# A change to a kernel

A Trainium2 kernel in raw Bass. Each change is traced through the code before it is run; then its result is given, and at the end why.

## The inputs

The reference program's inputs, by name, type and shape:

~~~text
x: float32 [2, 512, 1024]
ctx_4096: float32 [2, 1024, 1024]
L0_xattn_x1_scale: float32 [1]
L0_xattn_x1_zp: float32 [1]
L0_xattn_x2_scale: float32 [1]
L0_xattn_x2_zp: float32 [1]
L0_ffn_gate_w: float32 [1025, 3]
L0_ffn_gate_b: float32 [3]
L0_ffn_w1: float32 [3, 1024, 1024]
L0_ffn_b1: float32 [3, 1024]
L0_ffn_w2: float32 [3, 1024, 1024]
L0_ffn_b2: float32 [3, 1024]
~~~

## The kernel

This version passes the check below. Parts that the changes do not touch are left out, as marked.

~~~python
from contextlib import ExitStack
import struct
import concourse.bass as bass
from concourse import mybir
B, S, D = 2, 512, 1024
KC = 1024
P = 128
NE = 3
TOP_K = 2
VISION = int(S * 0.3)
LN_EPS = 1e-5
OFF = 1024.0
FILL = struct.unpack("f", struct.pack("I", 0x64006400))[0]
TT = S // P
KT = D // P
H = D // 2
# ... lines 17 to 43 left out
def place(order, n):
    for e, items in order.items():
        if n in items:
            return e, items.index(n) + 1
Q1T_BANK = [4, 5, 4, 5, 2, 3, 4, 4]
CONST_BANK = 7
GATE_BANK = 6
ATT_BANK = [[0, 2, 4, 6], [2, 6, 0, 2]]
COL_BANK = [6, 4]
ROW_BANK = [7, 5]
B1T_BANK = 5
HT_BANK = [[0, 0, 0, 0], [2, 4, 4, 4]]
LOGIT_BANK = 5
TURN_BANK = [0, 4]
# ... lines 58 to 62 left out
PRODUCTS = [(0, X_BANK, True, 0, 0),
            (1, Y_BANK, True, 0, 0),
            (0, X_BANK, False, 0, 1),
            (2, Z_BANK, True, 2, 1),
            (1, X_BANK, False, 2, 1),
# ... lines 68 to 76 stand in the diff
    x_v = x.rearrange("b (t p) d -> (b t) p d", p=P)
    out_v = out.rearrange("b (t p) d -> (b t) p d", p=P)
    ctx_v = ctx_in.rearrange("b (k p) n -> (b k) p n", p=P)
    w1_v = w1.rearrange("e (k p) n -> p (e k) n", p=P)
    w2_v = w2.rearrange("e (k p) n -> p (e k) n", p=P)
    b1_v = b1.rearrange("e (f p) -> (e f) p", p=P)
    with ExitStack() as st:
# ... lines 84 to 92 left out
        def sem(name):
            return st.enter_context(nc.semaphore(name))
# ... lines 95 to 101 left out
        raw = sb("raw", [P, RAW, D], F32)
        xres = sb("xres", [P, B * TT, D], F32)
        hT_hi = sb("hT_hi", [P, KT, S], F32R)
        hT_lo = sb("hT_lo", [P, KT, S], F32R)
        act_at = at[0]
        act_f = sb("act_f", [P, KT, S], F32)
        a_hi, a_lo = [], []
        for i in range(3):
            a_hi.append(sb(f"a_hi{i}", [P, TT, 2 * P], F32R))
# ... lines 111 to 117 stand in the diff
        q1T = []
        for b in range(B):
            q1T.append(sb(f"q1T{b}", [P, KT, S], F16, o)); o += KT * S * 2
        q1 = sb("q1", [P, 2, D], F16, o); o += 2 * D * 2
        q1c = q1[:].bitcast(U8).rearrange("p k (n two) -> p k n two", two=2)[:, :, :, 0]
        term_cols = sb("term_cols", [P, H], F32R, o); o += H * 4
        term_rows = sb("term_rows", [P, S], F32R, o); o += S * 4
        full_cols = sb("full_cols", [P, H], F32, o); o += H * 4
        full_rows = sb("full_rows", [P, S], F32, o); o += S * 4
        gwn = sb("gwn", [KT, P * NE], F32, o); o += P * NE * 4
        b1n = sb("b1n", [NE * KT, P], F32, o); o += P * 4
# ... lines 129 to 131 left out
        h_junk = sb("h_junk", [P, D], F32, w_slot[0])
# ... lines 133 to 137 left out
        small = sb("small", [1, 4 + 2 * NE], F32)
# ... lines 139 to 146 left out
        pick_logit = sb("pick_logit", [8, 4], F32)
# ... lines 148 to 155 left out
        h_rstd = sb("h_rstd", [P, B * TT], F32)
# ... lines 157 to 164 left out
        gbias = sb("gbias", [P, NE], F32)
        lg = sb("lg", [P, NE, TT], F32)
        ex = sb("ex", [P, NE, TT], F32)
        sc = sb("sc", [P, NE, TT], F32)
        sel = sb("sel", [P, 8, TT], F32)
# ... lines 170 to 174 left out
        dot = sb("dot", [P, NE, TT], F32)
        ps = st.enter_context(nc.psum_tensor("ps", [P, 8, 512], F32))
        x_in = [sem(f"x_in{i}") for i in range(B * TT)]
# ... lines 178 to 187 left out
        dots_done = sem("dots_done")
# ... lines 189 to 191 left out
        b2_in = sem("b2_in")
# ... lines 193 to 199 left out
        h_rstd_ready = sem("h_rstd_ready")
# ... lines 201 to 213 left out
        hT_ps = sem("hT_ps")
# ... lines 215 to 219 left out
        ratio_read = sem("ratio_read")
        logitT_ps = sem("logitT_ps")
        logitT_ready = sem("logitT_ready")
        logit_ps = sem("logit_ps")
        exp_in = sem("exp_in")
        exp_ready = sem("exp_ready")
# ... lines 226 to 246 left out
        y2_done = sem("y2_done")
        b2_used = sem("b2_used")
        out_done = [sem(f"out_done{b}") for b in range(B)]
# ... lines 250 to 264 left out
        def store_results(eng, b):
            for i in (1, 4, 5, 6):
                _, _, _, first, half = PRODUCTS[i]
                for j in range(2):
                    eng.wait_ge(y2_done, 2 * NP * (TOP_K * b + TOP_K - 1) + 2 * i + j + 1)
# ... lines 270 to 272 left out
        def _(sp):
            def load_x(i):
                sp.dma_start(xres[:, i, :], x_v[i]).then_inc(x_in[i], 16)
            def load_ctx(c):
                if c >= RAW:
                    wait_codes(sp, c - RAW)
                sp.dma_start(raw[:, c % RAW, :], ctx_v[c]).then_inc(raw_in[c % RAW], 16)
            def load_quarter(p, r, v, rows, half):
                for c in range(2):
                    slot = 2 * r + c
                    sp.dma_start(raw[:, slot, :].rearrange("p (k n) -> p k n", k=2),
                                 v[:, bass.ds(rows + 2 * c, 2), half * H:(half + 1) * H]
                                 ).then_inc(raw_in[slot], 16)
            def load_w1(p, q, e):
                if p == 0:
                    for slot in (2 * q, 2 * q + 1):
                        wait_codes(sp, RAW + slot)
                else:
                    last = (7, 8, 9, 10)[q]
                    sp.wait_ge(w_lo_ready, 2 * (QUARTERS * (p - 1) + last) + 2)
                load_quarter(p, q, w1_v, e * KT + 4 * (q % 2), q // 2)
            def load_w2(p, q, e):
# ... lines 295 to 300 stand in the diff
            load_x(3)
            load_ctx(0)
            load_ctx(1)
# ... lines 304 to 321 left out
            sp.dma_start(gate_rows[:], gate_w[0:D, :].rearrange("(a d) e -> a (d e)", a=1).to_broadcast([P, D * NE])
                         ).then_inc(rows_in, 16)
            for p in range(PAIRS):
                sp.wait_ge(sel_ready, p + 1)
# ... lines 326 to 340 stand in the diff
            for b in range(B):
                sp.wait_ge(out_done[b], 16 * 2 * TT)
        @block.gpsimd
        def _(pool):
            G = nc.gpsimd
            steps = [0]
            def then(ins):
                steps[0] += 1
                ins.then_inc(pool_step, 1)
                pool.wait_ge(pool_step, steps[0])
# ... lines 351 to 365 left out
            def x_rstd(i, n):
                cols = slice(i, i + n)
# ... lines 368 to 371 left out
            def h_power(i):
                col = slice(i, i + 1)
                pool.wait_ge(h_stats_ready, i + 1)
                then(G.tensor_scalar(h_var[:, col], mvh[:, col, 1], LN_EPS, None, ALU.add))
                then(G.tensor_tensor(h_rstd[:, col], h_var[:, col], neg_half[:, 0:1], ALU.pow))
            def h_offset(i):
                col = slice(i, i + 1)
                G.tensor_scalar(h_shift[:, col], mvh[:, i, 0:1], h_rstd[:, col], -1.0, ALU.mult, ALU.mult
                                ).then_inc(h_rstd_ready, 1)
# ... lines 381 to 383 left out
            def quant_ctx(c):
# ... lines 385 to 387 left out
                G.tensor_scalar(ctxc[c // KT][:, c % KT, :], raw[:, c % RAW, :], inv2, qp[:, 3:4],
                                ALU.mult, ALU.add).then_inc(ctx_quant["pool"], 1)
            def quant_x(i):
# ... lines 391 to 394 left out
                G.tensor_scalar(q1c[:, i % 2, :], xres[:, i, :], q1_scale[:, i:i + 1], q1_bias[:, i:i + 1],
                                ALU.mult, ALU.add).then_inc(q1_ready["pool"], 1)
            def second_h_tile(t):
                i = TT + t
                if t == 0:
                    pool.wait_ge(b2_used, TOP_K * TT)
                else:
                    pool.wait_ge(hT_ps, i)
                pool.wait_ge(h_rstd_ready, i + 1)
                G.tensor_scalar(b2row[:], xres[:, i, :], h_rstd[:, i:i + 1], h_shift[:, i:i + 1],
                                ALU.mult, ALU.add).then_inc(h_ready["pool"], 1)
            def h_tile(t):
                if t >= 2:
                    pool.wait_ge(hT_ps, t - 1)
                pool.wait_ge(h_rstd_ready, t + 1)
                G.tensor_scalar(hbuf[:, t % 2, :], xres[:, t, :], h_rstd[:, t:t + 1], h_shift[:, t:t + 1],
                                ALU.mult, ALU.add).then_inc(h_ready["pool"], 1)
# ... lines 412 to 428 left out
            h_power(0)
            h_offset(0)
# ... lines 431 to 433 left out
            h_power(1)
            h_offset(1)
            h_tile(1)
            h_power(2)
            h_offset(2)
            h_tile(2)
            h_power(3)
            h_offset(3)
# ... lines 442 to 450 stand in the diff
                                accum_op=ALU.add).then_inc(done, 16)
            def t3_sum(p):
                for slot in (2, 3, 4, 5):
# ... lines 454 to 460 left out
                pool.wait_ge(t2_in, 32 * p + 32)
                pool.wait_ge(w_lo_ready, 2 * (QUARTERS * p + 5) + 2)
                add_regions(10, 6, t4_in)
# ... lines 464 to 469 stand in the diff
            second_h_tile(1)
            t4_sum(1)
            second_h_tile(2)
            second_h_tile(3)
            for p in range(TOP_K, PAIRS):
# ... lines 475 to 478 left out
        def _(act):
# ... lines 480 to 493 left out
            def h_tile(t):
                if t >= 2:
                    act.wait_ge(hT_ps, t - 1)
                act.wait_ge(h_rstd_ready, t + 1)
# ... lines 498 to 528 left out
            def sum_h(b, t):
                i = b * TT + t
                act.wait_ge(h_rstd_ready, i + 1)
                if i:
                    act.wait_ge(abs_ready, i)
                if i == TT:
                    act.wait_ge(y2_done, 2 * NP - 2)
                junk = ps[:, Z_BANK:Z_BANK + 2, :].rearrange("p a n -> p (a n)") if b else h_junk[:]
                nc.scalar.activation(junk, xres[:, i, :], ACT.Abs,
                                     bias=h_shift[:, i:i + 1], scale=h_rstd[:, i:i + 1],
                                     accum_out=absum[:, i:i + 1]).then_inc(abs_ready, 1)
            def split_h(b, t):
                i = b * TT + t
                act.wait_ge(hT_ps, i + 1)
                if b:
                    act.wait_ge(g1_done, TOP_K * KT)
                for c in range(2):
                    nc.scalar.activation(hT_hi[:, 4 * c:4 * c + 4, t * P:(t + 1) * P],
                                         ps[:, HT_BANK[b][t] + c, :].rearrange("p (k s) -> p k s", k=4),
                                         ACT.Copy).then_inc(hT_hi_ready, 1)
# ... lines 549 to 562 stand in the diff
                    act.wait_ge(g2_done, 2 * NP * (p - 1) + 2 * (q + 4))
                elif p == 0 and q == 0:
                    act.wait_ge(abs_ready, TT)
                elif p == 0 and q in (2, 3):
                    act.wait_ge(attn_done, B * TT)
# ... lines 568 to 571 left out
                elif q > 7:
                    act.wait_ge(g2_done, 2 * NP * p + 2 * (q - 7))
# ... lines 574 to 583 left out
                nc.scalar.activation(w_hi[n % SLOTS][:, 2 * c:2 * c + 2, :], region(q)[:, 2 * c:2 * c + 2, :],
                                     ACT.Copy).then_inc(w_hi_ready, 1)
# ... lines 586 to 588 left out
            def s1_hi(p, k):
                act.wait_ge(s1_ready, TT * p + k + 1)
                nc.scalar.activation(a_hi[2][:, k, :], act_f[:, k, 2 * P:4 * P], ACT.Copy).then_inc(s1_hi_ready, 1)
            def late_hi(p, j):
                act.wait_ge(g2_done, 2 * NP * p + 2 * (j + 1))
# ... lines 594 to 605 left out
                nc.scalar.activation(dst[:], src, ACT.Copy).then_inc(late_hi_ready, 1)
            with nc.allow_non_contiguous_dma(reason="small operands"):
                for i, a in enumerate((s1, z1, s2, z2)):
                    act.dma_start(small[:, i:i + 1], a.rearrange("(a e) -> a e", a=1)).then_inc(scales_in, 16)
                act.dma_start(small[:, 4:4 + NE], gate_w[D:D + 1, :]).then_inc(small_in, 16)
                act.dma_start(small[:, 4 + NE:4 + 2 * NE], gate_b.rearrange("(a e) -> a e", a=1)
                              ).then_inc(small_in, 16)
                act.dma_start(gwn[:], gate_w[0:D, :].rearrange("(k p) e -> k (p e)", p=P)).then_inc(small_in, 16)
# ... lines 614 to 635 left out
            sum_h(0, 2)
            quant_ctx(15)
            split_h(0, 2)
# ... lines 639 to 647 stand in the diff
            w_hi_chunk(0, 1)
            w_hi_chunk(1, 0)
            w_hi_chunk(1, 1)
            act.wait_ge(b1T_ready, 1)
            for p in range(PAIRS):
                b, s = p // TOP_K, p % TOP_K
                e = act.value_load(expert[0:1, p:p + 1], min_val=0, max_val=NE - 1)
                for ee in range(NE):
                    with act.If(e == ee):
                        nc.scalar.preload_act_table(EXPERT_ACT[ee])
                        for f in range(KT):
# ... lines 659 to 664 left out
                            nc.scalar.activation(act_f[:, f, :], ps[:, G1_BANK + f % 2, :], EXPERT_ACT[ee],
                                                 bias=bias)
                            if f == 0 and p == 0:
                                act.wait_ge(hT_ps, TT)
                            if f == TT and p == 0:
                                act.wait_ge(attn_done, B * TT)
                            nc.scalar.activation(a_hi[f // TT][:, f % TT, :], ps[:, G1_BANK + f % 2, 0:2 * P],
# ... lines 672 to 674 left out
                            if p == 0 and f == 2:
                                pass
# ... lines 677 to 683 left out
                                w_hi_quarter(QUARTERS * p + 5)
                            if p == 1 and 1 <= f <= TT:
                                sum_h(1, f - 1)
# ... lines 687 to 692 stand in the diff
                    split_h(1, 1)
                w_hi_quarter(q + 7)
# ... lines 695 to 701 stand in the diff
                late_hi(p, 3)
                if p == 1:
                    split_h(1, 3)
# ... lines 705 to 709 left out
        def _(dve):
            steps = [0]
            def then(ins):
                steps[0] += 1
                ins.then_inc(dve_step, 1)
                dve.wait_ge(dve_step, steps[0])
            V = nc.vector
            stats_order = []
            def tile_stats(i, src, mv, done):
# ... lines 719 to 721 left out
                for c in range(2):
                    last = V.bn_stats(bn[:, n, c, :], src[:, c * H:(c + 1) * H])
# ... lines 724 to 729 left out
            def h_stats(i):
                dve.wait_ge(x1_ready, i + 1)
                tile_stats(i, xres[:, i, :], mvh, h_stats_ready)
# ... lines 733 to 735 left out
            def quant_ctx(c):
# ... lines 737 to 739 left out
                V.tensor_scalar(ctxc[c // KT][:, c % KT, :], raw[:, c % RAW, :], inv2, qp[:, 3:4],
                                ALU.mult, ALU.add).then_inc(ctx_quant["dve"], 1)
            def quant_x(i):
# ... lines 743 to 746 left out
                V.tensor_scalar(q1c[:, i % 2, :], xres[:, i, :], q1_scale[:, i:i + 1], q1_bias[:, i:i + 1],
                                ALU.mult, ALU.add).then_inc(q1_ready["dve"], 1)
            def h_tile(t):
                if t >= 2:
                    dve.wait_ge(hT_ps, t - 1)
                dve.wait_ge(h_rstd_ready, t + 1)
                V.tensor_scalar(hbuf[:, t % 2, :], xres[:, t, :], h_rstd[:, t:t + 1], h_shift[:, t:t + 1],
                                ALU.mult, ALU.add).then_inc(h_ready["dve"], 1)
            def load_q1T(i):
                dve.wait_ge(q1T_ps, i + 1)
                dve.wait_ge(off1_ready, 1)
                V.tensor_scalar(q1T[i // TT][:, :, i % TT * P:(i % TT + 1) * P],
                                ps[:, Q1T_BANK[i], :].bitcast(F16).rearrange("p (k s) -> p k s", k=KT),
                                off1, None, ALU.add).then_inc(q1T_ready["dve"], 1)
            def split_row_term(b):
                dve.wait_ge(row_hi, 2 * b + 2)
                V.scalar_tensor_tensor(out=term_rows[:], in0=term_rows[:].bitcast(F32), scalar=lo_sign[:, 3:4],
                                       in1=full_rows[:], op0=ALU.mult, op1=ALU.add).then_inc(row_term_ready, 1)
            def split_col_term(b):
                dve.wait_ge(col_hi, 2 * b + 2)
                V.scalar_tensor_tensor(out=term_cols[:], in0=term_cols[:].bitcast(F32), scalar=lo_sign[:, 1:2],
                                       in1=full_cols[:], op0=ALU.mult, op1=ALU.add).then_inc(col_term_ready, 1)
            def attn_add(b, t):
                i = b * TT + t
                dve.wait_ge(attn_done, i + 1)
                for c in range(2):
                    xt = xres[:, i, c * H:(c + 1) * H]
                    last = V.scalar_tensor_tensor(out=xt, in0=ps[:, ATT_BANK[b][t] + c, :], scalar=s12, in1=xt,
                                                  op0=ALU.mult, op1=ALU.add)
                last.then_inc(x1_ready, 1)
            def h_lo(b, t):
                i = b * TT + t
                for c in range(2):
                    dve.wait_ge(hT_hi_ready, 2 * i + c + 1)
                    V.tensor_tensor(hT_lo[:, 4 * c:4 * c + 4, t * P:(t + 1) * P],
                                    ps[:, HT_BANK[b][t] + c, :].rearrange("p (k s) -> p k s", k=4),
                                    hT_hi[:, 4 * c:4 * c + 4, t * P:(t + 1) * P].bitcast(F32),
                                    ALU.subtract).then_inc(hT_lo_ready, 1)
# ... lines 785 to 789 left out
            def router_bias(b):
# ... lines 791 to 793 left out
                V.tensor_reduce(vts[:], ps[:, RATIO_BANK[b], 0:2 * TT].rearrange("p (a t) -> p a t", a=2),
                                AX.X, ALU.add).then_inc(ratio_read, 1)
                dve.wait_ge(ratio_read, b + 1)
                then(V.tensor_scalar(ratio[:, 0:1], vts[:, 0:1], 1.0 / (VISION * D), 1e-8, ALU.mult, ALU.add))
                then(V.reciprocal(ratio[:, 1:2], ratio[:, 0:1]))
                then(V.tensor_scalar(ratio[:, 2:3], vts[:, 1:2], 1.0 / ((S - VISION) * D), ratio[:, 1:2],
# ... lines 800 to 814 stand in the diff
                                       op0=ALU.subtract, op1=ALU.mult, accum_out=dot[:, e, t:t + 1]
# ... lines 816 to 854 stand in the diff
                                       op0=ALU.add, op1=ALU.mult)
                then(V.scalar_tensor_tensor(out=one(5), in0=one(3), scalar=2.0, in1=one(2),
                                            op0=ALU.mult, op1=ALU.max))
                then(V.tensor_tensor(one(6), one(4), one(5), ALU.add))
# ... lines 859 to 864 stand in the diff
                then(V.tensor_tensor(e, d, ex[:, 2, :], ALU.add))
                V.tensor_tensor(mid, mid, c, ALU.max)
                then(V.reciprocal(f, e))
                V.tensor_tensor(top, top, f, ALU.mult)
                then(V.tensor_tensor(mid, mid, f, ALU.mult))
                then(V.tensor_tensor(a, top, mid, ALU.add))
                then(V.tensor_scalar(c, a, 1e-8, None, ALU.add))
                then(V.reciprocal(a, c))
                V.tensor_tensor(gate[:, 8 * b:8 * b + 4], top, a, ALU.mult)
                then(V.tensor_tensor(gate[:, 8 * b + 4:8 * b + 8], mid, a, ALU.mult))
                then(V.tensor_scalar(minus_gate[:, 8 * b:8 * b + 8], gate[:, 8 * b:8 * b + 8], -1.0, None, ALU.mult))
            def w_lo_chunk(n, c):
                dve.wait_ge(w_hi_ready, 2 * n + c + 1)
                V.tensor_tensor(w_lo[n % SLOTS][:, 2 * c:2 * c + 2, :], region(n % QUARTERS)[:, 2 * c:2 * c + 2, :],
                                w_hi[n % SLOTS][:, 2 * c:2 * c + 2, :].bitcast(F32), ALU.subtract
                                ).then_inc(w_lo_ready, 1)
            def w_lo_quarter(n):
                for c in range(2):
                    w_lo_chunk(n, c)
            def t1_sum(p):
                dve.wait_ge(t4_in, 32 * p + 32)
                dve.wait_ge(w_lo_ready, 2 * (QUARTERS * p + 6) + 2)
                V.tensor_tensor(region(7), region(6), region(9), ALU.subtract).then_inc(t1_ready, 1)
            def a_lo_block(p, f):
                V.tensor_tensor(a_lo[f // TT][:, f % TT, :], act_f[:, f, 0:2 * P],
                                a_hi[f // TT][:, f % TT, :].bitcast(F32), ALU.subtract).then_inc(a_lo_ready, 1)
            def s3_sum(p, k):
                dve.wait_ge(a_lo_ready, KT * p + k + 1)
                V.tensor_tensor(act_f[:, k, 0:2 * P], act_f[:, k, 0:2 * P], act_f[:, k, 2 * P:4 * P],
                                ALU.subtract).then_inc(s3_ready, 1)
            def s1_sum(p, k):
                dve.wait_ge(s3_ready, TT * p + k + 1)
                V.tensor_tensor(act_f[:, k, 2 * P:4 * P], act_f[:, TT + k, 2 * P:4 * P], act_f[:, k, 2 * P:4 * P],
                                ALU.subtract).then_inc(s1_ready, 1)
            def s1_lo(p, k):
                dve.wait_ge(s1_hi_ready, TT * p + k + 1)
                V.tensor_tensor(a_lo[2][:, k, :], act_f[:, k, 2 * P:4 * P], a_hi[2][:, k, :].bitcast(F32),
                                ALU.subtract).then_inc(s1_lo_ready, 1)
            def s2_sum(p, k):
                dve.wait_ge(s1_lo_ready, TT * p + k + 1)
                V.scalar_tensor_tensor(out=act_f[:, k, 2 * P:4 * P], in0=act_f[:, TT + k, 2 * P:4 * P], scalar=-1.0,
                                       in1=act_f[:, k, 0:2 * P], op0=ALU.mult, op1=ALU.subtract
                                       ).then_inc(s2_ready, 1)
            def s4_sum(p, k):
                dve.wait_ge(s2_ready, TT * p + k + 1)
                dve.wait_ge(a_lo_ready, KT * p + TT + k + 1)
                V.scalar_tensor_tensor(out=act_f[:, TT + k, 0:2 * P], in0=act_f[:, TT + k, 0:2 * P], scalar=-1.0,
                                       in1=act_f[:, k, 2 * P:4 * P], op0=ALU.mult, op1=ALU.subtract
                                       ).then_inc(s4_ready, 1)
            def late_lo(p, j):
                slot, f, c = ((0, 0, 2 * P), (1, 0, 0), (0, TT, 0), (2, TT, 2 * P))[j]
                dve.wait_ge(late_hi_ready, 4 * p + j + 1)
                V.tensor_tensor(a_lo[slot][:], act_f[:, f:f + TT, c:c + 2 * P], a_hi[slot][:].bitcast(F32),
                                ALU.subtract).then_inc(late_lo_ready, 1)
# ... lines 919 to 925 stand in the diff
            def result(p, i):
# ... lines 927 to 934 stand in the diff
                    t = first + j
                    xt = xres[:, p // TOP_K * TT + t, half * H:(half + 1) * H]
                    signed = (gate, minus_gate)[half]
                    V.scalar_tensor_tensor(out=xt, in0=ps[:, bank + j, :], scalar=signed[:, p * TT + t:p * TT + t + 1],
                                           in1=xt, op0=ALU.mult, op1=ALU.add).then_inc(y2_done, 1)
            def x_constant():
                dve.wait_ge(scales_ps, 1)
                then(V.tensor_copy(qp[:], ps[:, CONST_BANK, 0:4]))
                V.reciprocal(inv1, qp[:, 0:1]).then_inc(inv1_ready, 1)
                dve.wait_ge(inv1_ready, 1)
            def x_offset():
                then(V.tensor_copy(code1[:, 0:1], qp[:, 1:2]))
                then(V.tensor_copy(mid1, code1[:, 0:1]))
                V.tensor_tensor(d1, mid1, qp[:, 1:2], ALU.subtract)
                V.tensor_scalar(off1, mid1, -1.0, -OFF, ALU.mult, ALU.add).then_inc(off1_ready, 1)
# ... lines 950 to 952 left out
            def q1_scales(i, n):
                cols = slice(i, i + n)
                dve.wait_ge(q1_rstd_ready, i + n)
                then(V.tensor_scalar(q1_scale[:, cols], q1_rstd[:, cols], inv1, None, ALU.mult))
                for j in range(i, i + n):
                    ins = V.scalar_tensor_tensor(out=q1_bias[:, j:j + 1], in0=mvx[:, j, 0:1],
# ... lines 959 to 961 left out
            def term_constants():
# ... lines 963 to 977 left out
                V.scalar_tensor_tensor(out=row_bias, in0=is_row, scalar=cd, in1=is_col,
                                       op0=ALU.mult, op1=ALU.add).then_inc(terms_ready, 1)
# ... lines 980 to 1012 left out
            h_stats(0)
            attn_add(0, 1)
            attn_add(0, 2)
            h_stats(1)
            attn_add(0, 3)
            h_lo(0, 0)
            h_stats(2)
            h_stats(3)
# ... lines 1021 to 1024 left out
            q1_scales(6, 2)
            quant_x(7)
            tokens_abs(0)
            h_lo(0, 3)
# ... lines 1029 to 1035 stand in the diff
            attn_add(1, 0)
            attn_add(1, 1)
            w_lo_chunk(0, 0)
            w_lo_chunk(0, 1)
# ... lines 1040 to 1053 stand in the diff
                    a_lo_block(p, f)
                    if f < TT:
                        s3_sum(p, f)
                    else:
                        s1_sum(p, k)
                        if k:
# ... lines 1060 to 1091 stand in the diff
                        w_lo_quarter(q + 5)
                    if p == 1 and f == TT:
# ... lines 1094 to 1106 stand in the diff
                    h_lo(1, 0)
                    h_lo(1, 1)
                result(p, 1)
                w_lo_quarter(q + 7)
                late_lo(p, 1)
                w_lo_quarter(q + 8)
# ... lines 1113 to 1118 left out
                w_lo_quarter(q + 9)
# ... lines 1120 to 1122 left out
                    h_lo(1, 3)
                w_lo_quarter(q + 10)
                result(p, 5)
                if p + 1 < PAIRS:
# ... lines 1127 to 1134 stand in the diff
        def _(pe):
            T = nc.tensor
            def transpose_q1(i):
                e, count = place(Q1_ORDER, i)
# ... lines 1139 to 1147 left out
                bank = ps[:, Q1T_BANK[i], :].bitcast(F16)
                for k in range(KT):
                    last = T.transpose(bank[:, k * P:(k + 1) * P], q1[:, i % 2, k * P:(k + 1) * P], ident_b[:])
                last.then_inc(q1T_ps, 1)
            waited = set()
            def wait_ctx(b, k):
                c = b * KT + k
                if c not in waited:
                    waited.add(c)
                    wait_codes(pe, c)
            def wait_attn_bank(b, t):
# ... lines 1159 to 1169 left out
                elif (b, t) == (1, 2):
                    pe.wait_ge(hT_lo_ready, 2 * TT)
                    pe.wait_ge(ratio_read, 1)
                    pe.wait_ge(exp_in, 1)
                elif (b, t) == (1, 3):
                    pe.wait_ge(x1_ready, TT + 1)
            def row_sums(b):
                for t in range(TT):
                    wait_q1T(pe, b * TT + t)
                if b:
                    pe.wait_ge(logitT_ready, 1)
                for k in range(KT):
                    for c in range(2):
                        q = 32 * (2 * c + k % 2)
                        last = T.matmul(ps[q:q + 32, ROW_BANK[b], :], ones_b[:, 0:32], q1T[b][:, k, :],
                                        start=k < 2, stop=k >= KT - 2)
                last.then_inc(rowsum_ps, 1)
            def column_sums(b, k):
                if k == 0:
                    if b:
                        wait_q1T(pe, B * TT - 1)
                    else:
                        pe.wait_ge(gw_ready, 1)
                for i in (k, k + 1):
                    wait_ctx(b, i)
                    for c in range(2):
                        q = 32 * (2 * c + i % 2)
                        last = T.matmul(ps[q:q + 32, COL_BANK[b], :], ones_b[:, 0:32],
                                        ctxq[b][:, i, c * H:(c + 1) * H], start=i < 2, stop=i >= KT - 2)
                if k == KT - 2:
                    last.then_inc(colsum_ps, 1)
# ... lines 1201 to 1208 left out
            def add_terms(b, t):
                pe.wait_ge(row_term_ready, b + 1)
                pe.wait_ge(col_term_ready, b + 1)
                for c in range(2):
                    rows = slice(64 * c, 64 * c + 64)
                    last = T.matmul(ps[:, ATT_BANK[b][t] + c, :], term_rows[rows, t * P:(t + 1) * P],
                                    term_cols[rows, :], start=False, stop=True)
                last.then_inc(attn_done, 1)
            def transpose_h(b, t):
# ... lines 1218 to 1224 left out
                for c in range(2):
# ... lines 1226 to 1229 left out
                    if i == TT:
                        pe.wait_ge(abs_ready, B * TT)
                    elif i == TT + 1:
                        pe.wait_ge(act_ready, TOP_K * KT)
                    elif i > TT + 1:
                        pe.wait_ge(hT_lo_ready, 2 * i)
                    for k in range(4):
                        last = T.transpose(ps[:, HT_BANK[b][t] + c, k * P:(k + 1) * P],
                                           h[:, (4 * c + k) * P:(4 * c + k + 1) * P], ident[:])
                last.then_inc(hT_ps, 1)
            def gate_product(b, t):
                if b == 0 and t == 0:
                    pe.wait_ge(b1T_ready, 1)
                    pe.wait_ge(gw_ready, 1)
                pe.wait_ge(hT_lo_ready, 2 * (b * TT + t) + 2)
                tok = slice(t * P, (t + 1) * P)
                n = 0
                for k in range(KT):
                    for h in (hT_hi, hT_lo):
# ... lines 1249 to 1256 stand in the diff
                    pe.wait_ge(y2_done, 2 * NP)
                else:
# ... lines 1259 to 1271 stand in the diff
                gate_rows = gwn[:].rearrange("k (p e) -> k e p", e=NE)
                for e in range(NE):
                    last = T.transpose(ps[:, GATE_BANK, 8 + KT * e:8 + KT * (e + 1)], gate_rows[:, e, :],
                                       ident[0:KT, 0:KT])
                last.then_inc(gate_ps, 1)
            def turn_bias():
                pe.wait_ge(x1_ready, 3)
                T.transpose(ps[:, B1T_BANK, 0:NE * KT], b1n[:], ident[0:NE * KT, 0:NE * KT]).then_inc(b1T_ps, 1)
            pe.wait_ge(const_ready, 7)
            pe.wait_ge(scales_in, 16 * 4)
            T.matmul(ps[:, CONST_BANK, 0:4], ones[0:1, :], small[0:1, 0:4], start=True, stop=True
# ... lines 1283 to 1342 left out
            codes_product(1, 0, 2)
            gate_product(0, 0)
            codes_product(1, 0, 3)
# ... lines 1346 to 1363 stand in the diff
            column_sums(1, 4)
            column_sums(1, 6)
            codes_product(1, 2, 0)
# ... lines 1367 to 1385 left out
            def product(p, i, j):
# ... lines 1387 to 1389 left out
                for k in range(TT):
# ... lines 1391 to 1396 left out
                    for a, v in ((a_hi, w_hi), (a_hi, w_lo), (a_lo, w_hi)):
                        last = T.matmul(ps[:, bank + j, :], a[slot][:, k, tok], v[w][:, k, :],
# ... lines 1399 to 1401 left out
                last.then_inc(g2_done, 1)
            for p in range(PAIRS):
                for f in range(KT):
# ... lines 1405 to 1409 left out
                    elif p == 0 and f == 2:
                        pass
                    elif p == 0 and f == 3:
                        pass
# ... lines 1414 to 1417 left out
                    if p == TOP_K and f == 0:
                        pe.wait_ge(hT_lo_ready, 2 * B * TT)
# ... lines 1420 to 1422 left out
                    fs = slice(f % TT * P, (f % TT + 1) * P)
                    for k in range(KT):
# ... lines 1425 to 1427 left out
                        for w, h in ((w_hi, hT_hi), (w_hi, hT_lo), (w_lo, hT_hi)):
                            last = T.matmul(ps[:, G1_BANK + f % 2, :], w[q % SLOTS][:, k % TT, fs], h[:, k, :],
                                            start=n == 0, stop=n == 3 * KT - 1)
# ... lines 1431 to 1438 stand in the diff
                        pe.wait_ge(x1_ready, TT + 3)
                    elif i == 1 and p == 1:
                        pe.wait_ge(ratio_read, B)
# ... lines 1442 to 1451 left out
                    for j in range(2):
                        read = NP * p + (-1, -6, 0, -2, 2, 3, 4)[i]
                        if read >= 0:
                            pe.wait_ge(y2_done, 2 * read + j + 1)
# ... lines 1456 to 1480 left out
~~~

## The check

Each version is built for the chip and then run in the instruction-level simulator with its race detector on. The run must end, and the outputs must be finite and agree with the reference within bounds. A version can fail by a data race, a semaphore race, a deadlock, NaN or inf, wrong values, a read of memory that it has not written, or a refusal by the build. The simulator fills memory that was never written with NaN and refuses most reads of bytes that still belong to an earlier tile. The race detector takes semaphore waits and drains, with what follows from them, as order. Queue order serves between TensorE's matmuls and transposes, except in the row-tile case below; on another engine it does not order a compute instruction's write after an earlier compute instruction's read, whatever the distance. It also counts as data races, when nothing orders them, two engines on one PSUM bank and 32-partition quadrant, reads included; two matmuls from different row tiles of one tiling mode into one bank and quadrant; and two Pool instructions in which different Q7 cores both read or both write the same 16 partitions, the cores being counted from each operand's start partition. A wait on an engine's compute instruction covers its earlier compute instructions. Most reads of SBUF or PSUM bytes last written under another tensor's name are refused, padding included.

## Change 1, to the kernel above

~~~diff
--- before.py
+++ after.py
@@ -68,9 +68,10 @@
             (0, Z_BANK, False, 0, 1),
             (2, X_BANK, False, 2, 0)]
 NP = len(PRODUCTS)
-EARLY_DOTS = 3
+DOTS_BEFORE = [NE * (TT - 1), NE * TT, NE * (2 * TT - 1)]
 SLOTS = 4
 QUARTERS = 4 + NP
+FIRST, OTHERS = slice(0, 1), slice(1, TT)
 REGION = [0, 1, 2, 3, 0, 3, 0, 0, 1, 2, 3]
 EXPERT_ACT = [ACT.Tanh, ACT.Gelu, ACT.Silu]
 def build(nc, x, ctx_in, s1, z1, s2, z2, gate_w, gate_b, w1, b1, w2, b2, out):
@@ -111,7 +112,7 @@
             a_lo.append(sb(f"a_lo{i}", [P, TT, 2 * P], F32R))
         hbuf = sb("hbuf", [P, 2, D], F32, act_at + KT * D * 2)
         b2row = sb("b2row", [P, D], F32)
-        lgT = b2row[0:8, 0:S]
+        lgT = b2row[0:8, 0:P]
         ctxq = [sb(f"ctxq{b}", [P, KT, D], F16, act_at + b * (KT * D * 2 + 2 * D * 4)) for b in range(B)]
         ctxc = [ctxq[b][:].bitcast(U8).rearrange("p k (n two) -> p k n two", two=2)[:, :, :, 0] for b in range(B)]
         o = w_slot[1]
@@ -295,6 +296,12 @@
                 sp.wait_ge(w_lo_ready, 2 * (QUARTERS * p + q) + 2)
                 block_row, half = ((0, 0), (0, 1), (1, 1), (1, 0))[q]
                 load_quarter(p, q, w2_v, e * KT + 4 * block_row, half)
+            def load_b2(p, e):
+                if p:
+                    sp.wait_ge(b2_used, TT * p)
+                if p == TOP_K:
+                    sp.wait_ge(hT_ps, B * TT)
+                sp.dma_start(b2row[:], b2[bass.ds(e, 1), :].to_broadcast([P, D])).then_inc(b2_in, 16)
             load_x(0)
             load_x(1)
             load_x(2)
@@ -326,15 +333,14 @@
                 e = sp.value_load(expert[0:1, p:p + 1], min_val=0, max_val=NE - 1)
                 load_w1(p, 0, e)
                 load_w1(p, 1, e)
-                if p:
-                    sp.wait_ge(b2_used, TT * p)
-                if p == TOP_K:
-                    sp.wait_ge(hT_ps, B * TT)
-                sp.dma_start(b2row[:], b2[bass.ds(e, 1), :].to_broadcast([P, D])).then_inc(b2_in, 16)
+                if p % TOP_K == 0:
+                    load_b2(p, e)
                 load_w1(p, 2, e)
                 load_w1(p, 3, e)
                 for q in range(4):
                     load_w2(p, q, e)
+                if p % TOP_K:
+                    load_b2(p, e)
                 if p == TOP_K:
                     store_results(sp, 0)
             store_results(sp, 1)
@@ -442,9 +448,6 @@
             h_tile(3)
             x_rstd(6, 2)
             quant_x(6)
-            for t in range(TT):
-                h_power(TT + t)
-                h_offset(TT + t)
             def add_regions(into, other, done):
                 for c in range(2):
                     G.dma_start(region(into)[:, 2 * c:2 * c + 2, :], region(other)[:, 2 * c:2 * c + 2, :],
@@ -464,6 +467,9 @@
             t3_sum(0)
             t2_sum(0)
             t4_sum(0)
+            for t in range(TT):
+                h_power(TT + t)
+                h_offset(TT + t)
             t3_sum(1)
             second_h_tile(0)
             t2_sum(1)
@@ -549,14 +555,12 @@
             def load_bias():
                 act.wait_ge(b1T_ps, 1)
                 nc.scalar.activation(b1T[:], ps[:, B1T_BANK, 0:NE * KT], ACT.Copy).then_inc(b1T_ready, 1)
-            def gate_logits(b):
-                act.wait_ge(logitT_ps, b + 1)
-                if b:
-                    act.wait_ge(logit_ps, b)
-                nc.scalar.activation(lgT, ps[0:8, LOGIT_BANK, :], ACT.Copy).then_inc(logitT_ready, 1)
-            def gate_exp(b):
-                act.wait_ge(exp_in, b + 1)
-                nc.scalar.activation(ex[:], lg[:], ACT.Exp).then_inc(exp_ready, 1)
+            def gate_logits():
+                act.wait_ge(logitT_ps, 1)
+                nc.scalar.activation(lgT, ps[0:8, LOGIT_BANK, 0:P], ACT.Copy).then_inc(logitT_ready, 1)
+            def gate_exp(b, cols, n):
+                act.wait_ge(exp_in, n)
+                nc.scalar.activation(ex[:, :, cols], lg[:, :, cols], ACT.Exp).then_inc(exp_ready, 1)
             def w_hi_chunk(n, c):
                 p, q = n // QUARTERS, n % QUARTERS
                 if p > 0 and q < 4:
@@ -639,9 +643,9 @@
             quant_ctx(14)
             sum_h(0, 3)
             split_h(0, 3)
-            gate_logits(0)
+            gate_logits()
             load_q1T(7)
-            gate_exp(0)
+            gate_exp(0, FIRST, 1)
             row_term(1)
             col_term(1)
             w_hi_chunk(0, 0)
@@ -687,6 +691,8 @@
                 q = QUARTERS * p
                 s1_hi(p, 3)
                 w_hi_quarter(q + 6)
+                if s == 0:
+                    gate_exp(b, OTHERS, 2 + 2 * b)
                 late_hi(p, 0)
                 if p == 1:
                     split_h(1, 0)
@@ -695,7 +701,7 @@
                 late_hi(p, 1)
                 w_hi_quarter(q + 8)
                 if p == 1:
-                    gate_exp(1)
+                    gate_exp(1, FIRST, 3)
                     split_h(1, 2)
                 late_hi(p, 2)
                 w_hi_quarter(q + 9)
@@ -800,15 +806,15 @@
                                      ALU.mult, ALU.mult))
                 then(V.scalar_tensor_tensor(out=gbias[:], in0=gw_last, scalar=ratio[:, 2:3], in1=gb,
                                             op0=ALU.mult, op1=ALU.add))
-            def gate_dot(n):
-                t, e = n // NE, n % NE
-                i = TT + t
+            def gate_dot(b, t, e):
+                i = b * TT + t
+                n = NE * (i - 1) + e
                 dve.wait_ge(h_stats_ready, i + 1)
                 dve.wait_ge(rows_in, 16)
                 if n:
                     dve.wait_ge(dots_done, n)
-                if n == EARLY_DOTS:
-                    dve.wait_ge(y2_done, 2 * NP)
+                if n in DOTS_BEFORE:
+                    dve.wait_ge(y2_done, 2 * NP * (DOTS_BEFORE.index(n) + 1))
                 V.scalar_tensor_tensor(out=ps[:, X_BANK:X_BANK + 2, :].rearrange("p a n -> p (a n)"),
                                        in0=xres[:, i, :], scalar=mvh[:, i, 0:1],
                                        in1=gate_rows[:].rearrange("p (d e) -> p e d", e=NE)[:, e, :],
@@ -816,39 +822,43 @@
                                        ).then_inc(dots_done, 1)
             def turned_scores():
                 dve.wait_ge(logit_ps, 1)
-                lps = ps[:, TURN_BANK[0], 0:4 * TT].rearrange("p (t e) -> p e t", e=4)
+                lps = ps[:, TURN_BANK[0], 0:4]
                 for e in range(NE):
-                    last = V.tensor_scalar(sc[:, e, :], lps[:, e, :], gbias[:, e:e + 1], None, ALU.add)
+                    last = V.tensor_scalar(sc[:, e, FIRST], lps[:, e:e + 1], gbias[:, e:e + 1], None, ALU.add)
                 then(last)
-            def dot_scores():
-                dve.wait_ge(dots_done, NE * TT)
-                dve.wait_ge(h_rstd_ready, B * TT)
+            def dot_scores(b, cols):
+                first, end = b * TT + cols.start, b * TT + cols.stop
+                dve.wait_ge(dots_done, NE * (end - 1))
+                dve.wait_ge(h_rstd_ready, end)
                 for e in range(NE):
-                    last = V.tensor_tensor(dot[:, e, :], dot[:, e, :], h_rstd[:, TT:B * TT], ALU.mult)
+                    last = V.tensor_tensor(dot[:, e, cols], dot[:, e, cols], h_rstd[:, first:end], ALU.mult)
                 then(last)
                 for e in range(NE):
-                    last = V.tensor_scalar(sc[:, e, :], dot[:, e, :], gbias[:, e:e + 1], None, ALU.add)
+                    last = V.tensor_scalar(sc[:, e, cols], dot[:, e, cols], gbias[:, e:e + 1], None, ALU.add)
                 then(last)
-            def score_steps():
-                top, a = sel[:, 0, :], sel[:, 3, :]
-                then(V.tensor_tensor(a, sc[:, 0, :], sc[:, 1, :], ALU.max))
-                then(V.tensor_tensor(top, a, sc[:, 2, :], ALU.max))
+            def score_steps(cols):
+                top, a = sel[:, 0, cols], sel[:, 3, cols]
+                then(V.tensor_tensor(a, sc[:, 0, cols], sc[:, 1, cols], ALU.max))
+                then(V.tensor_tensor(top, a, sc[:, 2, cols], ALU.max))
                 for e in range(NE):
-                    last = V.tensor_tensor(lg[:, e, :], sc[:, e, :], top, ALU.subtract)
+                    last = V.tensor_tensor(lg[:, e, cols], sc[:, e, cols], top, ALU.subtract)
                 last.then_inc(exp_in, 1)
+            def rank(cols, n):
+                top, low, mid, a, c = (sel[:, i, cols] for i in range(5))
+                dve.wait_ge(exp_ready, n)
+                V.tensor_tensor(a, ex[:, 0, cols], ex[:, 1, cols], ALU.max)
+                then(V.tensor_tensor(c, ex[:, 0, cols], ex[:, 1, cols], ALU.min))
+                V.tensor_tensor(low, c, ex[:, 2, cols], ALU.min)
+                then(V.tensor_tensor(top, a, ex[:, 2, cols], ALU.max))
             def choose_experts(b):
-                top, low, mid, a, c = (sel[:, i, :] for i in range(5))
-                dve.wait_ge(exp_ready, b + 1)
-                V.tensor_tensor(a, ex[:, 0, :], ex[:, 1, :], ALU.max)
-                then(V.tensor_tensor(c, ex[:, 0, :], ex[:, 1, :], ALU.min))
-                V.tensor_tensor(low, c, ex[:, 2, :], ALU.min)
-                then(V.tensor_tensor(top, a, ex[:, 2, :], ALU.max))
+                rank(FIRST, 2 * b + 1)
+                top, low = sel[0:1, 0, FIRST], sel[0:1, 1, FIRST]
                 one = lambda i: pick[0:1, i:i + 1]
                 e0 = lambda e: ex[0:1, e, 0:1]
-                V.tensor_tensor(one(0), e0(0), top[0:1, 0:1], ALU.is_lt)
-                V.tensor_tensor(one(1), e0(1), top[0:1, 0:1], ALU.is_lt)
-                V.tensor_tensor(one(2), e0(1), low[0:1, 0:1], ALU.is_le)
-                then(V.tensor_tensor(one(3), e0(2), low[0:1, 0:1], ALU.is_le))
+                V.tensor_tensor(one(0), e0(0), top, ALU.is_lt)
+                V.tensor_tensor(one(1), e0(1), top, ALU.is_lt)
+                V.tensor_tensor(one(2), e0(1), low, ALU.is_le)
+                then(V.tensor_tensor(one(3), e0(2), low, ALU.is_le))
                 V.scalar_tensor_tensor(out=expert[0:1, 2 * b:2 * b + 1], in0=one(1), scalar=1.0, in1=one(0),
                                        op0=ALU.add, op1=ALU.mult).then_inc(sel_ready, 1)
                 V.scalar_tensor_tensor(out=one(4), in0=one(1), scalar=1.0, in1=one(0),
@@ -859,6 +869,7 @@
                 V.tensor_scalar(expert[0:1, 2 * b + 1:2 * b + 2], one(6), -1.0, 3.0, ALU.mult, ALU.add
                                 ).then_inc(sel_ready, 1)
             def gate_values(b):
+                rank(OTHERS, 2 * b + 2)
                 top, _, mid, a, c, d, e, f = (sel[:, i, :] for i in range(8))
                 V.tensor_tensor(mid, a, ex[:, 2, :], ALU.min)
                 then(V.tensor_tensor(d, ex[:, 0, :], ex[:, 1, :], ALU.add))
@@ -919,7 +930,8 @@
             def bias_add(p, t):
                 if t == 0:
                     dve.wait_ge(b2_in, 16 * p + 16)
-                    dve.wait_ge(y2_done, 2 * NP * p)
+                    dve.wait_ge(y2_done, 2 * NP * (p // TOP_K * TOP_K + 1))
+                    dve.wait_ge(b2_used, TT * p)
                 xt = xres[:, p // TOP_K * TT + t, :]
                 V.scalar_tensor_tensor(out=xt, in0=b2row[:], scalar=gate[:, p * TT + t:p * TT + t + 1],
                                        in1=xt, op0=ALU.mult, op1=ALU.add).then_inc(b2_used, 1)
@@ -927,8 +939,10 @@
                 _, bank, _, first, half = PRODUCTS[i]
                 for j in range(2):
                     n = 2 * NP * p + 2 * i + j
-                    if i == 0:
+                    if i == 0 and p % TOP_K:
                         dve.wait_ge(b2_used, TT * p + TT)
+                    elif i == 0:
+                        dve.wait_ge(dots_done, NE * (TT * (p // TOP_K + 1) - 1))
                     elif i in (1, 4, 5):
                         dve.wait_ge(y2_done, n + 1 - 2 * {1: 1, 4: 1, 5: 3}[i])
                     dve.wait_ge(g2_done, n + 1)
@@ -1029,7 +1043,7 @@
             load_q1T(6)
             router_bias(0)
             turned_scores()
-            score_steps()
+            score_steps(FIRST)
             choose_experts(0)
             split_row_term(1)
             split_col_term(1)
@@ -1040,14 +1054,10 @@
             w_lo_chunk(1, 0)
             w_lo_chunk(1, 1)
             attn_add(1, 2)
-            gate_values(0)
             attn_add(1, 3)
             h_stats(4)
             for p in range(PAIRS):
                 q = QUARTERS * p
-                if p == 1:
-                    gate_dot(3)
-                    gate_dot(4)
                 for f in range(KT):
                     k = f - TT
                     dve.wait_ge(act_ready, p * KT + f + 1)
@@ -1060,32 +1070,40 @@
                             s1_lo(p, k - 1)
                             s2_sum(p, k - 1)
                             s4_sum(p, k - 1)
-                    if f == 0:
-                        if p > 0:
-                            w_lo_quarter(q + 3)
-                        else:
-                            pass
+                    if f == 0 and p > 0:
+                        w_lo_quarter(q + 3)
                     elif f == 2 and p == 0:
                         w_lo_quarter(2)
                         w_lo_quarter(3)
-                    if f < TT:
-                        bias_add(p, f)
-                    if p == 0 and f == 0:
-                        h_stats(5)
-                        h_stats(6)
-                    elif p == 0 and f == 1:
-                        h_stats(7)
-                        gate_dot(0)
-                    elif p == 0 and f == 2:
-                        gate_dot(1)
-                        gate_dot(2)
-                    elif p == 1 and f in (0, 1):
-                        gate_dot(5 + f)
-                    elif p == 1 and f == 2:
-                        gate_dot(7)
-                        gate_dot(8)
-                    elif p == 1 and f in (3, 4, 5):
-                        gate_dot(6 + f)
+                    if p == 0:
+                        if f == 0:
+                            gate_dot(0, 1, 0)
+                            gate_dot(0, 1, 1)
+                        elif f == 1:
+                            gate_dot(0, 1, 2)
+                            gate_dot(0, 2, 0)
+                        elif f == 3:
+                            gate_dot(0, 2, 1)
+                            gate_dot(0, 2, 2)
+                        elif f > 3 and f < KT - 1:
+                            gate_dot(0, 3, f - TT)
+                    elif p == TOP_K:
+                        if f < 3:
+                            gate_dot(1, 1, f)
+                        if f in (1, 2, 3):
+                            gate_dot(1, 2, f - 1)
+                        elif f > 3 and f < KT - 1:
+                            gate_dot(1, 3, f - TT)
+                    elif f < 2:
+                        bias_add(p - 1, 2 * f)
+                        bias_add(p - 1, 2 * f + 1)
+                    elif f in (3, 4):
+                        bias_add(p, 2 * f - 6)
+                        bias_add(p, 2 * f - 5)
+                    if p == 1:
+                        if f < 3:
+                            h_stats(TT + 1 + f)
+                            gate_dot(1, 0, f)
                     if f == 3:
                         w_lo_quarter(q + 4)
                     elif f == 4:
@@ -1094,13 +1112,18 @@
                         tokens_abs(1)
                     elif p == 1 and f == 6:
                         router_bias(1)
-                        dot_scores()
-                        score_steps()
+                        dot_scores(1, FIRST)
+                        score_steps(FIRST)
+                    elif p % TOP_K == 0 and f == 7:
+                        dot_scores(p // TOP_K, OTHERS)
+                        score_steps(OTHERS)
                 s1_lo(p, 3)
                 s2_sum(p, 3)
                 s4_sum(p, 3)
                 w_lo_quarter(q + 6)
                 late_lo(p, 0)
+                if p % TOP_K == 0:
+                    gate_values(p // TOP_K)
                 result(p, 0)
                 t1_sum(p)
                 if p == 1:
@@ -1127,8 +1150,6 @@
                     w_lo_quarter(q + QUARTERS)
                     w_lo_quarter(q + QUARTERS + 1)
                 result(p, 6)
-                if p == 1:
-                    gate_values(1)
                 if p + 1 < PAIRS:
                     w_lo_quarter(q + QUARTERS + 2)
         @block.tensor
@@ -1249,8 +1270,7 @@
                         last = T.matmul(ps[0:8, LOGIT_BANK, tok], gw_parts[:, k, :], h[:, k, tok],
                                         start=n == 0, stop=n == 2 * KT - 1)
                         n += 1
-                if t == TT - 1:
-                    last.then_inc(logitT_ps, 1)
+                last.then_inc(logitT_ps, 1)
             def sum_abs(b):
                 pe.wait_ge(vt_ready, 2 * b + 2)
                 if b:
@@ -1259,13 +1279,10 @@
                     pe.wait_ge(hT_lo_ready, 2 * TT)
                 T.matmul(ps[:, RATIO_BANK[b], 0:2 * TT], ones[:], vt[:].rearrange("p a t -> p (a t)"),
                          start=True, stop=True).then_inc(ratio_ps, 1)
-            def gate_turn(b):
-                pe.wait_ge(logitT_ready, b + 1)
-                pe.wait_ge(ratio_read, b + 1)
-                for t in range(TT):
-                    last = T.matmul(ps[:, TURN_BANK[b], 4 * t:4 * t + 4], lgT[:, t * P:(t + 1) * P], pick_logit[:],
-                                    start=True, stop=True)
-                last.then_inc(logit_ps, 1)
+            def gate_turn():
+                pe.wait_ge(logitT_ready, 1)
+                pe.wait_ge(ratio_read, 1)
+                T.matmul(ps[:, TURN_BANK[0], 0:4], lgT, pick_logit[:], start=True, stop=True).then_inc(logit_ps, 1)
             def turn_gate_weights():
                 pe.wait_ge(small_in, 16 * SMALL)
                 T.matmul(ps[:, GATE_BANK, 0:2 * NE], ones[0:1, :], small[0:1, 4:4 + 2 * NE], start=True, stop=True)
@@ -1346,18 +1363,15 @@
             codes_product(1, 0, 4)
             transpose_h(0, 2)
             codes_product(1, 0, 5)
-            gate_product(0, 1)
             codes_product(1, 0, 7)
             codes_product(1, 1, 7)
             transpose_h(0, 3)
             codes_product(1, 1, 6)
-            gate_product(0, 2)
             transpose_q1(6)
             codes_product(1, 0, 6)
             sum_abs(0)
-            gate_product(0, 3)
             transpose_q1(7)
-            gate_turn(0)
+            gate_turn()
             row_sums(1)
             column_sums(1, 0)
             column_sums(1, 2)
@@ -1431,8 +1445,8 @@
                             n += 1
                     last.then_inc(g1_done, 1)
                 for i in range(NP):
-                    if i == 0 and p < TOP_K:
-                        pe.wait_ge(dots_done, (EARLY_DOTS, NE * TT)[p])
+                    if i == 0 and p < len(DOTS_BEFORE):
+                        pe.wait_ge(dots_done, DOTS_BEFORE[p])
                     if i == 0 and p == 0:
                         pe.wait_ge(x1_ready, TT + 2)
                     elif i == 1 and p == 0:
~~~

### Trace

1. The hunks, in order.
- `DOTS_BEFORE` = [3·3, 3·4, 3·7] = [9, 12, 21] replaces `EARLY_DOTS`. `FIRST` is tile 0 and `OTHERS` is tiles 1 to 3.
- `lgT` shrinks to `b2row[0:8, 0:P]`.
- SP: `load_b2` is split off. It is issued after w1 quarter 1 for p = 0, 2 and after the w2 loads for p = 1, 3. Semaphores b2_in, b2_used, hT_ps.
- Pool: `h_power`/`h_offset` for tiles 4 to 7 move behind `t4_sum(0)`.
- ACT: `gate_logits()` copies 128 columns of bank 5. `gate_exp` runs on columns, four calls in all.
- DVE: `gate_dot(b, t, e)` gets a new numbering. `turned_scores`, `dot_scores`, `score_steps`, `rank`, `choose_experts`, `gate_values`, `bias_add` and `result` change, and so does the schedule inside the p loop.
- PE: `gate_product(0, 1..3)` and three of the turns go. logitT_ps now counts each product. The dots_done wait covers p = 0, 1, 2.

2. `lgT` and the gate logits. `gate_product(0, 0)` writes bank 5, columns 0 to 127, and increments logitT_ps to 1. ACT waits for 1 and writes [8, 128]. PE waits `logitT_ready, 1` and runs one matmul, with `lgT` stationary and `pick_logit` [8, 4] moving, into bank 0. `turned_scores` reads three of the four columns after logit_ps 1. Every element read was written, and the shapes agree.

3. The removed products carried `hT_lo_ready` waits up to 8. Does the turn into bank 0 still follow the readers of tile 3's transposes (HT_BANK[0][3] = 0, banks 0 and 1)? `gate_turn` waits `ratio_read, 1`, raised in `router_bias(0)`. DVE issues that after `h_lo(0, 3)`, which itself waits for the last `hT_hi_ready` of the tile. Both readers are covered. The next user of bank 5, `row_sums(1)`, keeps `pe.wait_ge(logitT_ready, 1)`.

4. SP and b2row. `load_b2(0)` follows sel_ready 1, hence logit_ps 1, hence the PE read of `lgT`. `load_b2(1)` waits b2_used 4, after `load_w2(1, 3)` has waited for w_lo quarter 14. DVE makes quarter 14 at p = 1, f = 0 (`w_lo_quarter(q + 3)`) and brings b2_used to 4 at f = 1. `bias_add(1, 0)` at f = 3 then waits b2_in 32. That chain does not close on itself.

5. Pool and tiles 4 to 7. ACT at p = 1 runs `sum_h(1, f - 1)` for f = 1 to 4 and needs h_rstd_ready 5 to 8. `h_stats(4)` stands before the loop, and `h_stats(5)`, `(6)`, `(7)` are at p = 1, f = 0, 1, 2, so each comes at least one f before ACT asks for it. DVE at f + 1 needs act_ready of f + 1, and ACT waits there only for statistics already issued. `second_h_tile(0)` wants b2_used 8, reached at f = 4. Closed.

6. DVE, p = 0: the dots. n = NE·(i − 1) + e.
- f = 0: i = 1, n = 0, 1.
- f = 1: n = 2 and i = 2, n = 3.
- f = 3: n = 4, 5.
- f = 4, 5, 6: i = 3, n = 6, 7, 8.
Each waits `dots_done, n`, exactly the number already issued. The total is 9. PE waits for 9 before product 0 of p = 0, and `result(0, 0)` waits NE·3 = 9. Both are met.

7. Can the first dot's junk write to X_BANK overtake a DVE read of the attention banks on DVE's own queue? Its `h_stats_ready` wait is only for 2, which is old. But `s3_sum(0, 0)`, issued before it at f = 0, waits `a_lo_ready` 1. That is raised by `a_lo_block(0, 0)`, which stands after `attn_add(1, 3)`. A wait on that instruction covers the earlier reads. Closed.

8. Exponentials. At p = 0, f = 7 `score_steps(OTHERS)` raises exp_in to 2. ACT takes it after quarter 6, and DVE's `gate_values(0)` waits exp_ready 2. ACT's `late_hi` stands behind the exp, and DVE's `late_lo(0, 0)` waits for that; neither needs `gate_values(0)`. For batch 1, `FIRST` is exp_in 3. Values and order hold for p = 0 and p = 1.

9. DVE, p = 1: f = 0, 1, 2 give `gate_dot(1, 0, f)`, i = 4, n = 9, 10, 11. For n = 9 the index in `DOTS_BEFORE` is 0, so the wait is `y2_done` 14, which the results of p = 0 supply. After this dots_done reaches 12. PE's wait at p = 1 is 12, met. `dot_scores(1, FIRST)` waits NE·(5 − 1) = 12, met. `result(1, 0)` waits b2_used 8, met.

10. DVE, p = 2 = TOP_K. The branch reads
`if f < 3: gate_dot(1, 1, f)` and then `if f in (1, 2, 3): gate_dot(1, 2, f - 1)`.
- f = 0: i = 5, e = 0, n = 12. The waits are dots_done 12 and y2_done 28 (index 1), both supplied by p = 0 and 1. dots_done becomes 13.
- f = 1: `gate_dot(1, 1, 1)`, n = 13, wait for 13. dots_done becomes 14.
- f = 1, next call: `gate_dot(1, 2, 0)`, i = 6, n = 3·5 + 0 = 15. The line `if n: dve.wait_ge(dots_done, n)` asks for 15.
Only 14 dots have been issued. The one with n = 14 is `gate_dot(1, 1, 2)`, which the loop emits at f = 2, later on this same queue.

11. Is another source of dots_done possible? The only printed increment is `.then_inc(dots_done, 1)` in `gate_dot`, executed by DVE. The calls are 9 + 3 + 2 = 14 up to this wait. PE only waits on the semaphore. The VectorE queue is strictly FIFO by the Trainium skill's TensorE page on queue depths, so the increment behind the wait cannot come forward. DVE stands for ever. PE then stops at `dots_done` 21 before product 0 of p = 2 at the latest, since `DOTS_BEFORE[2]` = 21. ACT and SP stop behind their own waits, so the run cannot end.

12. Remaining places. The interleaving at f = 2 would ask for 16 in the same manner. In count alone, 12 + 9 = 21 would satisfy PE and `dot_scores(1, OTHERS)`, which waits NE·7 = 21. At p = 2 only the order is at fault. `bias_add(p - 1, …)` at p = 3 is not reached. The values of X_BANK and G1_BANK and some waits of `transpose_h` are in left-out lines; nothing printed shows a conflict during p = 0 or 1.

13. Weighing. The unmet wait at p = 2, f = 1 does not depend on timing: 15 is required with 14 possible. No race or wrong access was found ahead of it in the printed lines. The forecast is a hang on the vector queue in the third pair, found either by the build or by the simulator stopping.

Verdict before the run: it deadlocks (chance of passing: 2 in 100).

### Result

The version deadlocked.

~~~text
DeadlockException: Deadlock detected!
simulate(): machine quiescent with 15 timeline(s) still parked — deadlock:
  Core 0: DVE waits for an instruction of its own.
  The program has branches, so an instruction said to be still to come may never run.
  Core 0: DVE is stuck at I-2635 (TensorScalarPtr, kernel.py:818): dots_done (Sem126) is 14 and must be >= 15. DVE I-2635
~~~

## Trying a fix

Step 10 found this fault: I-2635 at line 818 is `gate_dot(1, 2, 0)`, n = 15, with `dots_done` at 14. The two `if` lines under `p == TOP_K` put tile 2's first dot ahead of `gate_dot(1, 1, 2)`; the calls must be issued in order of n.

~~~diff
--- before.py
+++ after.py
@@ -1089,8 +1089,7 @@
                             gate_dot(0, 3, f - TT)
                     elif p == TOP_K:
-                        if f < 3:
-                            gate_dot(1, 1, f)
-                        if f in (1, 2, 3):
-                            gate_dot(1, 2, f - 1)
+                        if f < 4:
+                            for n in ((0,), (1, 2), (3, 4), (5,))[f]:
+                                gate_dot(1, 1 + n // NE, n % NE)
                         elif f > 3 and f < KT - 1:
                             gate_dot(1, 3, f - TT)
~~~

The calls at p = 2 now carry n = 12; 13, 14; 15, 16; 17; then 18, 19, 20, each with exactly n dots issued before it, ending at 21 for the PE and `dot_scores(1, OTHERS)`. Each f keeps its number of dots. The remaining risk is a fault hidden behind the hang: the `b2row` reload and late bias additions at p = 3, or a bank shared through left-out lines. The printed waits there appear to close. Chance of passing: 84 in 100.

The patched version passed the check.

The patched version passed, so the order of the dots at p = 2 now meets its waits in the simulator; it was not run on a chip. The patch cures the fault: no wait is changed, and each f keeps its number of dots, so no part of the change and no overlap is given up. The bank sharing that the forecast left open rested partly on left-out lines. No other place needs mending.

## Why change 1 failed

`gate_dot` waits with `if n: dve.wait_ge(dots_done, n)`, where n comes from the tile and the expert. The wait can be met only if n dots are issued before it on the same queue. The rule comes from the code and the message, and the Trainium skill's TensorE page adds that VectorE's queue is strict FIFO. Before the change, `gate_dot(n)` took the number itself and the loop issued the numbers in ascending order. A chip would hang as well (not run), because an increment behind an unmet wait on one queue cannot arrive.

The trace in hindsight. The verdict before the run was right. Step 10 decided it by running f = 0 and f = 1 by hand; step 11 excluded any other increment among the printed lines.

Step 12 says "The interleaving at f = 2 would ask for 16 in the same manner". That does not hold. At f = 2, `gate_dot(1, 1, 2)` has n = 14 and `gate_dot(1, 2, 1)` has n = 16. Counting calls alone, 15 dots stand before the first and 16 before the second, so neither wait would be unmet; the unmet wait is the one for 15.

The pass of the patched version shows that the moved loads, statistics and exponentials stand in the simulator. The banks in step 12 rested on left-out lines.

To carry over. When calls that each wait for a number computed from their indices are rescheduled on one in-order queue, list those numbers in emission order and check that each wait is at most the count already issued before it.
